# A change to a kernel

A Trainium2 kernel in raw Bass. Each change is traced through the code before it is run; then its result is given, and at the end why.

## The inputs

From the reference program:

~~~python
kernel_name = 'mk_decoder_preln_d2_seqx_r8_617a9c'
~~~

The reference program's inputs, by name, type and shape:

~~~text
x: float32 [8, 256, 128]
ctx_1024: float32 [8, 256, 128]
mask_SxS2_ik0: int32 [256, 256]
L0_attn_A_real: float32 [128]
L0_attn_A_imag: float32 [128]
L0_attn_B: float32 [128, 128]
L0_attn_C: float32 [128, 128]
L0_xattn_Wq: float32 [128, 128]
L0_xattn_bq: float32 [128]
L0_xattn_Wk: float32 [128, 128]
L0_xattn_bk: float32 [128]
L0_xattn_Wv: float32 [128, 128]
L0_xattn_bv: float32 [128]
L0_xattn_Wo: float32 [128, 128]
L0_xattn_bo: float32 [128]
L0_ffn_Wg: float32 [128, 128]
L0_ffn_bg: float32 [128]
L0_ffn_We: float32 [8, 128, 128]
L0_ffn_be: float32 [8, 128]
L1_attn_bv_q: float32 [128]
L1_attn_bv_k: float32 [128]
L1_attn_bv_v: float32 [128]
L1_xattn_Wq: float32 [128, 128]
L1_xattn_bq: float32 [128]
L1_xattn_Wk: float32 [128, 128]
L1_xattn_bk: float32 [128]
L1_xattn_Wv: float32 [128, 128]
L1_xattn_bv: float32 [128]
L1_xattn_Wo: float32 [128, 128]
L1_xattn_bo: float32 [128]
L1_ffn_Wg: float32 [8, 128]
L1_ffn_W1: float32 [8, 256, 128]
L1_ffn_W2: float32 [8, 128, 256]
L1_ffn_W3: float32 [8, 256, 128]
~~~

## The kernel

This version passes the check below. Parts that the changes do not touch are left out, as marked.

~~~python
from contextlib import ExitStack
import concourse.bass as bass
from concourse import mybir
ALU = mybir.AluOpType
ACT = mybir.ActivationFunctionType
AX = mybir.AxisListType
F32 = mybir.dt.float32
BF16 = mybir.dt.bfloat16
I32 = mybir.dt.int32
P = 128
B, S, D = 8, 256, 128
NT = B * S // P
H, HD = 16, 8
E = 8
HID = 256
CAP = B * S // E
# ... lines 17 to 23 left out
SLOT = 16
SLOTS = 2 * B
NTILE = SLOT * SLOTS
LEAD = 24
AT = dict(
# ... lines 29 to 35 left out
    ff_norm=33, ff_apply=35, ff_turn=38, ff_copy=38, ff_logit=41, ff_lcopy=40, ff_max=42, ff_exp=43, ff_hot=43,
    ff_inv=45, ff_hturn=44, ff_hcopy=44, ff_hstore=48, ff_hload=52, ff_mask0=53, ff_mask1=57, ff_mask2=61, ff_mask3=63,
    ff_expert0=64, ff_expert1=64, ff_relu=65, ff_add=64, ff_stats=66,
# ... lines 39 to 45 stand in the diff
            ff_turn=(0, 0), ff_logit=(2, 1), ff_hturn=(2, 0), ff_expert=(0, 1),
            sg_turn=(2, 0), sg_score=(1, None), sg_out=(1, 1), mask=(2, None))
FIRST, END = -60, NTILE + 40
NSSM, NQ, NFF, NSG, NQ1, NMOE = range(6)
NORMS = 6
EARLY = dict(ssm=(0, 8, 4), ctx=(0, 8, 4), k=(0, 5, 4), q=(0, 8, 4))
def due(step, first, count):
    i, left = divmod(step - first, SLOT)
# ... lines 54 to 60 left out
def decoder(nc, a, out):
    ctx = ExitStack()
    with ctx:
        def sb(name, shape, dt=F32):
            return ctx.enter_context(nc.sbuf_tensor(name, shape, dt))
        def sem(name):
            return ctx.enter_context(nc.semaphore(name))
# ... lines 68 to 71 left out
        score_ps = [bank(f"score_ps{i}") for i in range(2)]
        st_ps = [bank(f"st_ps{i}") for i in range(2)]
        pv_ps = bank("pv_ps")
        work_ps = [bank(f"work_ps{i}") for i in range(3)]
        lane_ps, o_ps, t_ps = work_ps[0:2], pv_ps, work_ps[2]
        quad_ps = [o_ps, t_ps]
# ... lines 78 to 91 stand in the diff
        blockf = sb("blockf", [P, P])
        emask = sb("emask", [P, E])
# ... lines 94 to 103 left out
        CQ, CK, CAR, CAI, CSQ, CSK, CV = 0, 2, 4, 5, 6, 7, 8
        sgn = sb("sgn", [P, 4])
        svb = sb("svb", [P, P])
        wg_pad = sb("wg_pad", [P, 248])
# ... lines 108 to 113 left out
        t1, t2 = sb("t1", [P, S]), sb("t2", [P, S])
# ... lines 115 to 117 left out
        z6 = sb("z6", [P, NT, D])
# ... lines 119 to 133 left out
        kraw, qraw = ring("kraw", 2, [P, S]), ring("qraw", 2, [P, S])
# ... lines 135 to 177 left out
        zT6 = oT_all[:, :, :].rearrange("p a (b n) -> p (a b) n", n=P)
        xgT = z_all[:, :, :].rearrange("p a (b n) -> p (a b) n", n=P)
        xg = probs_all[:, 16:24, :].rearrange("p a (b n) -> p (a b) n", n=P)
# ... lines 181 to 200 stand in the diff
        nm8 = sb("nm8", [P, E])
        rs8 = sb("rs8", [P, E])
# ... lines 203 to 205 left out
        def dram(name, shape, dt):
            return nc.dram_tensor(name, shape, dt, kind="Internal").ap()
# ... lines 208 to 214 stand in the diff
        pool_const, pool_step, pool_late = sem("pool_const"), sem("pool_step"), sem("pool_late")
        act_setup, setup_ps, setup_act = sem("act_setup"), sem("setup_ps"), sem("setup_act")
# ... lines 217 to 223 left out
        z_ready = [sem(f"z_ready{i}") for i in range(NORMS)]
# ... lines 225 to 236 left out
        s_psum, s_maxed = sem("s_psum"), sem("s_maxed")
        m_split, mT_psum, m_copied = sem("m_split"), sem("mT_psum"), sem("m_copied")
        m_neg, emx_ready, em_ready = sem("m_neg"), sem("emx_ready"), sem("em_ready")
        st_psum, exp_done = sem("st_psum"), sem("exp_done")
# ... lines 241 to 248 left out
        tanh_done, aw_ready = sem("tanh_done"), sem("aw_ready")
        rows_out = sem("rows_out")
# ... lines 251 to 261 stand in the diff
        up_psum, tanh1_done, hT_ready = sem("up_psum"), sem("tanh1_done"), sem("hT_ready")
        down_psum, y_ready = sem("down_psum"), sem("y_ready")
# ... lines 264 to 272 left out
        SCORE_AT = tuple((pair, qt) for pair in range(8) for qt in range(2))
        def spot(item):
            i, half_ = SPOT[item]
# ... lines 276 to 287 left out
        turn_moe = []
        for src, dst in ((w1n, w1T), (w3n, w3T)):
            turn_moe += [([src[:, i, :] for i in range(4 * j, 4 * j + 4)], dst[:, 4 * j:4 * j + 4, :]) for j in range(4)]
        turn_moe += [([w2n[:, 2 * j + i // 2, P * (i % 2):P * (i % 2) + P] for i in range(4)],
# ... lines 292 to 299 stand in the diff
            return a[n].rearrange("(n o) -> n o", o=1)
        N_SMALL = 13
        @block.sync
        def _(sp):
# ... lines 304 to 315 left out
            sp.dma_start(x_all[:, 2:NT, :], a["x"][1:B].rearrange("b (t p) d -> p (b t) d", p=P)).then_inc(ld_x, 16)
# ... lines 317 to 325 left out
            def store_parts(src_parts, scr, plan, stored):
                slot = 0
                for run in plan:
                    n = len(run)
                    src = src_parts[:, run[0]:run[0] + 1, :].to_broadcast([P, n, S]) if run[0] == run[-1] else \
                        src_parts[:, 0:n, :]
                    sp.dma_start(scr[slot:slot + n].rearrange("s p n -> p s n"), src).then_inc(stored, 16)
# ... lines 333 to 368 left out
            for step in range(FIRST, END):
# ... lines 370 to 390 left out
                if step == AT["moe_load"]:
# ... lines 392 to 394 left out
                    sp.dma_start(w1n[:, :, :], a["L1_ffn_W1"].rearrange("e (t p) c -> p (e t) c", p=P)).then_inc(ld_moe, 16)
                    sp.dma_start(w3n[:, :, :], a["L1_ffn_W3"].rearrange("e (t p) c -> p (e t) c", p=P)).then_inc(ld_moe, 16)
                    sp.dma_start(w2n[:, :, :], a["L1_ffn_W2"].rearrange("e c h -> c e h")).then_inc(ld_moe, 16)
# ... lines 398 to 408 stand in the diff
        def _(pool):
            n = [0]
            def step_(ins):
                n[0] += 1
                ins.then_inc(pool_step, 1)
                pool.wait_ge(pool_step, n[0])
            ts, tt = pool.tensor_scalar, pool.tensor_tensor
            step_(pool.memset(ident[:, :], 0.0))
            step_(pool.affine_select(out=ident[:, :], in_=ident[:, :], compare_op=ALU.not_equal, fill=1.0,
                                     base=0, pattern=[[-1, P]], channel_multiplier=1))
# ... lines 419 to 421 left out
            pool.memset(wg_pad[:, :], 0.0).then_inc(pool_const, 1)
# ... lines 423 to 438 left out
            pool.memset(stk_f[96:128, 0:24 * P], 1.0 + 0x3F80 / float(2 ** 23)).then_inc(pool_const, 1)
            pool.wait_ge(pool_const, 3)
            def constants():
                pool.iota(iota_rev[:, :], pattern=[[-1, P]], base=P, channel_multiplier=0,
                          allow_small_or_imprecise_dtypes=True)
                step_(pool.memset(halfmask[:, :], 0.5))
                for c in (0, 256):
                    ins = pool.affine_select(out=halfmask[:, c:c + P], in_=halfmask[:, c:c + P], compare_op=ALU.is_ge,
                                             fill=0.0, base=0, pattern=[[1, P]], channel_multiplier=-1)
# ... lines 448 to 460 stand in the diff
                                             base=-E * i, pattern=[[-1, E]], channel_multiplier=1))
                step_(pool.tensor_copy(below[:, :].rearrange("p (c e) -> p c e", e=E),
                                       emask[:, :].unsqueeze(1).to_broadcast([P, NT, E])))
                pool.tensor_copy(blockf[:, :], below[:, :])
                step_(pool.tensor_copy(blockb[:, :], below[:, :]))
                pool.affine_select(out=below[:, :].rearrange("p (c e) -> p c e", e=E),
                                   in_=below[:, :].rearrange("p (c e) -> p c e", e=E), compare_op=ALU.is_gt,
                                   fill=0.0, base=0, pattern=[[E, NT], [0, E]], channel_multiplier=-1
# ... lines 469 to 475 left out
            def decayed(b):
                pool.wait_ge(scan_done, b + 1)
                tt(ha[b % 2][:, 0, :], ga[b % 2][:, 0, :], t1[:, :], ALU.mult)
                tt(ha[b % 2][:, 1, :], ga[b % 2][:, 1, :], t2[:, :], ALU.mult).then_inc(h_ready, 1)
            def split(src, parts, done):
# ... lines 481 to 483 left out
                tt(parts[:, 2, :], rest[:, :], parts[:, 1, :], ALU.subtract).then_inc(done, 1)
# ... lines 485 to 492 left out
            def split_max(k):
                pool.wait_ge(s_maxed, SLOT * (k + 1))
# ... lines 495 to 502 left out
                tt(part(2), rest_, part(1), ALU.subtract).then_inc(m_split, 1)
            def masked_part(b):
# ... lines 505 to 507 left out
                tt(em[b % 2][:, :, :, :], mvx[b % 2][:, :, :, :],
                   emx[b % 2][:, :, :].unsqueeze(3).to_broadcast([P, 2, H, 9]), ALU.mult).then_inc(em_ready, 1)
            def add_experts(b):
                pool.wait_ge(relu_done, b + 1)
                tt(xs(b), xs(b), ytmp[b % 2][:, :, :], ALU.add).then_inc(x_ready[NFF], 1)
            def sign_norm(b):
# ... lines 514 to 521 left out
                ins.then_inc(z_ready[NSG], 1)
                pool.wait_ge(z_ready[NSG], b + 1)
# ... lines 524 to 557 left out
            def gather(u):
                pool.indirect_dma_start(out=xg[:, u, :], out_offset=None, in_=zrows[:, :],
                                        in_offset=bass.IndirectOffsetOnAxis(ap=ids[:, u:u + 1], axis=0)
                                        ).then_inc(gathered[u if u < 2 else u // 2 + 1], 16)
            def scatter(u):
                pool.wait_ge(y_ready, u + 1)
                wait(pool, scattered, 32 * (u // 2))
                pool.indirect_dma_start(out=out.rearrange("b s d -> (b s) d"),
                                        out_offset=bass.IndirectOffsetOnAxis(ap=ids[:, u:u + 1], axis=0),
# ... lines 567 to 577 stand in the diff
                scatter(2 * e)
                scatter(2 * e + 1)
# ... lines 580 to 583 left out
        def _(act):
            def copy(o, i):
                return act.activation(o, i, ACT.Copy)
# ... lines 587 to 594 left out
            def turned(i):
                act.wait_ge(setup_ps, i + 1)
                n = len(turn[i][0]) * P
                src, dst = banks[i][:, 0:n].rearrange("p (k n) -> p k n", n=P), turn[i][1]
                if i == 1:
                    src = src.rearrange("p k (h d) -> p k h d", d=HD)
                    dst = dst.rearrange("p k (d h) -> p k h d", d=HD)
                copy(dst, src).then_inc(setup_act, 1)
# ... lines 603 to 607 left out
            act.activation(svs, svrow, ACT.Sign).then_inc(act_setup, 1)
            turned(2)
            def norm_apply(i, b, o):
# ... lines 611 to 614 left out
                ins.then_inc(z_ready[i], 1)
            def z_turned(i, b, o, ps):
                act.wait_ge(zT_psum[i], b + 1)
                copy(o, ps).then_inc(zT_ready[i], 1)
            def context_turned(b):
                act.wait_ge(ctxT_psum, b + 1)
                copy(ctxT[:, b, :], spot("ctx_turn")).then_inc(ctxT_ready, 1)
            def keys(k):
                act.wait_ge(kv_psum, k + 1)
                wait(act, k_split, k - 1)
                act.activation(kraw[k % 2][:, :], spot("kv_mm")[:, 0:S], ACT.Identity,
                               bias=cols[:, CK + k // B:CK + k // B + 1]).then_inc(k_raw, 1)
# ... lines 627 to 629 left out
            def masked_values(b):
                act.wait_ge(mv_psum, b + 1)
                wait(act, em_ready, b - 1)
                copy(mvx[b % 2][:, :, :, :], spot("mv_mm")[:, 0:2 * H * 9]).then_inc(mv_ready, 1)
            def queries(k):
                act.wait_ge(q_psum, k + 1)
                wait(act, q_split, k - 1)
                act.activation(qraw[k % 2][:, :], spot("q_mm"), ACT.Identity,
                               bias=cols[:, CQ + k // B:CQ + k // B + 1]).then_inc(q_raw, 1)
            def maxima_turned(k):
# ... lines 640 to 642 left out
                copy(mT[k % 2][:, :], spot("max_turn")[0:48, :]).then_inc(m_copied, 1)
# ... lines 644 to 646 left out
            def exps(n):
# ... lines 648 to 650 left out
                act.activation(probs[n % 12][:, :, :], st_ps[n % 2][:, :], ACT.Exp, scale=SCALE).then_inc(exp_done, 1)
            def evacuate(n):
                act.wait_ge(pv_done, 2 * n + 2)
                copy(oT_all[:, n % 8, :], pv_ps[:, 0:S]).then_inc(o_evac, 1)
            def attention_turned(k):
# ... lines 656 to 658 left out
                copy(attT[k % 2][:, :], spot("att_turn")).then_inc(attT_ready, 1)
            def logits(b):
                act.wait_ge(lg_psum, b + 1)
                wait(act, hot_ready, b - 1)
                copy(lexp[b % 2][:, :, :], spot("ff_logit")).then_inc(lg_copied, 1)
            def logit_exps(b):
                act.wait_ge(lg_max, b + 1)
                wait(act, lg_exp, b)
                for t in range(2):
                    ins = act.activation(ejunk[:, t, :], lexp[b % 2][:, t, :], ACT.Exp,
                                         bias=lmax[b % 2][:, 2 + t:3 + t], accum_out=lmax[b % 2][:, 4 + t:5 + t])
                ins.then_inc(lg_exp, 1)
            def hot_turned(b):
# ... lines 672 to 675 left out
                copy(hotTb[b % 2][:, :], spot("ff_hturn")[0:E, :]).then_inc(hotT_ready, 1)
# ... lines 677 to 684 left out
            def signs(b):
                act.wait_ge(zT_psum[NSG], b + 1)
                wait(act, sg_psum, b - 1)
                act.activation(kb[b % 2][:, :], spot("sg_turn"), ACT.Sign)
                act.activation(qb[b % 2][:, :], spot("sg_turn"), ACT.Sign, scale=sgn[:, 2:3]).then_inc(zT_ready[NSG], 1)
            def tanhs(b):
                act.wait_ge(sg_psum, b + 1)
# ... lines 692 to 697 stand in the diff
                if 0 <= step < NTILE:
                    exps(step)
# ... lines 700 to 746 left out
                for b in due(step, AT["sg_sign"], B):
                    signs(b)
                for b in due(step, AT["sg_tanh"], B):
# ... lines 750 to 763 stand in the diff
                act.wait_ge(xgT_psum, u + 1)
                copy(xgT[:, u, :], lane_ps[u % 2][:, 0:P]).then_inc(xgT_ready, 1)
            def gated(u):
# ... lines 767 to 769 left out
                act.activation(act1[u % 2], score_ps[u % 2][:, 0:S], ACT.Tanh, scale=0.5).then_inc(tanh1_done, 1)
# ... lines 771 to 778 left out
        def _(pe):
            mm = nc.tensor.matmul
            tr = nc.tensor.transpose
# ... lines 782 to 806 left out
            def z_turn(i, b, z, item):
                pe.wait_ge(z_ready[i], b + 1)
# ... lines 809 to 812 left out
            def drive(b):
                pe.wait_ge(zT_ready[NSSM], b + 1)
                ps = take("ssm_drive", wa_ready, b + 1)
                mm(ps[:, :], wT[:, SB, :], zT_ssm[b % 2], start=True, stop=True).then_inc(w_psum, 1)
# ... lines 817 to 849 left out
            def queries(k):
# ... lines 851 to 853 left out
                mm(ps[:, :], wT[:, WQ + l, :], zT_q[k % 2], start=True, stop=True).then_inc(q_psum, 1)
            def score_tile(n):
# ... lines 856 to 858 left out
                wait(pe, s_maxed, n - 1)
                pair, qt = SCORE_AT[u]
# ... lines 861 to 871 left out
            def st_bias(n):
                wait(pe, exp_done, n - 1)
                mm(st_ps[n % 2][:, :], identb[:, :], mbias[:, n % 2, :].unsqueeze(1).to_broadcast([P, 2, S]),
                   start=True, stop=False)
            def st_tile(n):
# ... lines 877 to 881 left out
                if not masked:
                    wait(pe, exp_done, n - 1)
# ... lines 884 to 888 left out
            def values(n):
                k, q = divmod(n, NQUAD)
                o, i = divmod(q, 2)
                pe.wait_ge(exp_done, 4 * n + 4)
# ... lines 893 to 943 left out
            def hot_turn(b):
                pe.wait_ge(hot_ready, b + 1)
                ps = take("ff_hturn", hotT_ready, b + 1)
                for t in range(2):
                    ins = tr(ps[0:E, P * t:P * t + P], hot[b % 2][:, t, :], ident[:, :])
                ins.then_inc(hotT_psum, 1)
            def experts(b, t):
                ps = take("ff_expert", relu_done, b + 1) if t == 0 else spot("ff_expert")
                y = ps[:, P * t:P * t + P]
                mm(y, hotT[b % 2][:, P * t:P * t + P], b_exp[:, :], start=True, stop=False)
# ... lines 954 to 959 stand in the diff
                mm(ps[:, 0:S], kb[b % 2][:, 0:P], qb[b % 2][:, :], start=True, stop=True)
                mm(ps[:, S:S + P], kb[b % 2][:, P:S], qb[b % 2][:, P:S], start=True, stop=True).then_inc(sg_psum, 1)
            def sign_out(b):
# ... lines 963 to 965 left out
                mm(ps[:, 0:P], w[:, 0:P], v[:, 0, :], start=True, stop=True)
                mm(ps[:, P:2 * P], w[:, P:S], v[:, 0, :], start=True, stop=False)
                mm(ps[:, P:2 * P], w[:, S:384], v[:, 1, :], start=False, stop=True).then_inc(y_psum[NSG], 1)
            for step in range(FIRST, END):
# ... lines 970 to 1018 left out
                    z_turn(NSG, b, z_sg[b % 2], "sg_turn")
                for b in due(step, AT["sg_score"], B):
# ... lines 1021 to 1053 stand in the diff
            pe.wait_ge(pick_ready, 4)
            mm(t_ps[:, 152:153], below[:, :], cum[:, P - 1:P], start=True, stop=True)
            mm(t_ps[:, 160:160 + E], ones[:, :], g[:, 24:24 + E], start=True, stop=True).then_inc(pick_psum, 1)
# ... lines 1057 to 1068 stand in the diff
                    pe.wait_ge(y_ready, u - 1)
                for t in range(2):
                    ins = mm(quad_ps[u % 2][:, 0:P], hT[u % 2][:, t, :], w2T[:, 2 * (u // 2) + t, :],
                             start=(t == 0), stop=(t == 1))
                ins.then_inc(down_psum, 1)
            pe.wait_ge(moe_wT, len(turn_moe))
            def turn_in(u):
# ... lines 1076 to 1081 left out
                tr(lane_ps[u % 2][:, 0:P], xg[:, u, :], ident[:, :]).then_inc(xgT_psum, 1)
# ... lines 1083 to 1102 left out
        def _(dve):
            n = [0]
            def link(ins):
                n[0] += 1
                ins.then_inc(dve_chain, 1)
                dve.wait_ge(dve_chain, n[0])
            ts, tt, stt = dve.tensor_scalar, dve.tensor_tensor, dve.scalar_tensor_tensor
# ... lines 1110 to 1137 left out
            tt(v[M2], v[T1_], v[Z0], ALU.add).then_inc(tab_sq, 1)
# ... lines 1139 to 1169 left out
            def small_weights():
# ... lines 1171 to 1182 left out
                tt(row_parts[:, 2, :, :], row_rest, row_parts[:, 1, :, :], ALU.subtract).then_inc(rows_split, 1)
# ... lines 1184 to 1186 left out
            def mask_bias():
# ... lines 1188 to 1190 left out
                ts(mbias[:, :, :], turned, -1.0, -BIG, ALU.add, ALU.mult).then_inc(mbias_ready, 1)
# ... lines 1192 to 1201 left out
            def residual(i, b, ps):
                dve.wait_ge(y_psum[i], b + 1)
                tt(xs(b), xs(b), ps.rearrange("p (t d) -> p t d", t=2), ALU.add).then_inc(x_ready[i], 1)
# ... lines 1205 to 1207 left out
            def maximum(m):
                k, u = divmod(m, SLOT)
                pair, qt = SCORE_AT[u]
# ... lines 1211 to 1214 left out
                if k < B:
                    dve.tensor_reduce(mx[k % 2][:, qt, 2 * pair:2 * pair + 2], s2, AX.X, ALU.max).then_inc(s_maxed, 1)
                else:
# ... lines 1218 to 1221 left out
                    ins.then_inc(s_maxed, 1)
            def masked_max(b):
                k = B + b
                dve.wait_ge(s_maxed, SLOT * (k + 1))
                wait(dve, em_ready, b - 1)
                ts(emx[b % 2][:, :, :], mx[k % 2][:, :, :], -SCALE, -1.0e-9, ALU.mult, ALU.min).then_inc(m_neg, 1)
            def normalise(k):
# ... lines 1229 to 1239 left out
                tt(a4, t4[:, :, :, 0:HD], r4.unsqueeze(3).to_broadcast([P, 16, 2, HD]), ALU.mult).then_inc(norm_done, 1)
# ... lines 1241 to 1250 left out
            def one_hot(b):
# ... lines 1252 to 1255 left out
                dve.tensor_reduce(hot[b % 2][:, :, :], lhit[:, :, :].rearrange("p t (g e) -> p t e g", e=E),
                                  AX.X, ALU.max).then_inc(hot_ready, 1)
# ... lines 1258 to 1267 left out
            for step in range(FIRST, END):
# ... lines 1269 to 1311 left out
                for b in due(step, AT["sg_add"], B):
                    residual(NSG, b, spot("sg_out"))
# ... lines 1314 to 1357 stand in the diff
            link(dve.tensor_copy(g[:, 5:6], t_ps[:, 148:149]))
            link(ts(cum[:, :], cum[:, :], g[:, 5:6], g[:, 4:5], ALU.add, ALU.is_le))
            link(tt(eq[:, :], eq[:, :], cum[:, :], ALU.mult))
            link(tt(sel[:, :], sel[:, :], eq[:, :], ALU.add))
            dve.wait_ge(gate_exp, 1)
            dve.tensor_tensor_scan(cum[:, :], ones[:, :], sel[:, :], 0.0, ALU.mult, ALU.add)
            link(dve.tensor_tensor_reduce(eq[:, :], ex[:, :], sel[:, :], 1.0, 0.0, ALU.mult, ALU.add, g[:, 22:23]))
            ts(g[:, 24:24 + E], emask[:, :], g[:, 22:23], None, ALU.mult).then_inc(pick_ready, 1)
            dve.wait_ge(pick_psum, 5)
            dve.reciprocal(rs8[:, :], t_ps[:, 160:160 + E])
            link(dve.tensor_copy(g[:, 6:7], t_ps[:, 152:153]))
            link(stt(pos[:, :], cum[:, :], g[:, 6:7], sel[:, :], ALU.add, ALU.mult))
            ts(pos[:, :], pos[:, :], -1.0, None, ALU.add).then_inc(pick_ready, 1)
            dve.wait_ge(pick_psum, 6)
            link(dve.tensor_copy(slot_i[:, :], t_ps[:, 256:384]))
            ts(high_i[:, :], slot_i[:, :], 4, None, ALU.arith_shift_right)
# ... lines 1374 to 1390 stand in the diff
                dve.wait_ge(wslot_ready, u + 1)
                if e >= 2:
# ... lines 1393 to 1395 left out
            for u in range(UNITS):
                dve.wait_ge(ws_psum, u + 1)
                ts(wlog[:, u:u + 1], lane_ps[u % 2][:, S:S + 1], nm8[:, u // 2:u // 2 + 1], None,
                   ALU.add).then_inc(ws_added, 1)
# ... lines 1400 to 1429 left out
~~~

## The check

Each version is built for the chip and then run in the instruction-level simulator with its race detector on. The run must end, and the outputs must be finite and agree with the reference within bounds. A version can fail by a data race, a semaphore race, a deadlock, NaN or inf, wrong values, a read of memory that it has not written, or a refusal by the build. The simulator fills memory that was never written with NaN and refuses most reads of bytes that still belong to an earlier tile. The race detector takes semaphore waits and drains, with what follows from them, as order. Queue order serves between TensorE's matmuls and transposes, except in the row-tile case below; on another engine it does not order a compute instruction's write after an earlier compute instruction's read, whatever the distance. It also counts as data races, when nothing orders them, two engines on one PSUM bank and 32-partition quadrant, reads included; two matmuls from different row tiles of one tiling mode into one bank and quadrant; and two Pool instructions in which different Q7 cores both read or both write the same 16 partitions, the cores being counted from each operand's start partition. A wait on an engine's compute instruction covers its earlier compute instructions. Most reads of SBUF or PSUM bytes last written under another tensor's name are refused, padding included.

## Change 1, to the kernel above

~~~diff
--- before.py
+++ after.py
@@ -39,7 +39,9 @@
     sg_norm=66, sg_turn=74, sg_sign=74, sg_score=76, sg_tanh=77, sg_weight=77, sg_out=83, sg_add=83, sg_stats=85,
     moe_norm=158, moe_apply=165,
     small_read=-52, rows_store=-30, mask_bits=26, mask_turn=32, mask_bias=35,
-    constants=-20, constants_moe=206, moe_load=216,
+    constants=-20, constants_moe=246, moe_load=216,
+    gate_turn0=262, gate_turn1=263, gate_turn2=267, gate_turn3=268,
+    gate_copy0=263, gate_copy1=264, gate_copy2=268, gate_copy3=269,
 )
 SPOT = dict(q_turn=(1, 0), q_mm=(0, 0), max_turn=(0, 0), out_turn=(2, None), att_turn=(0, 0), att_proj=(0, 1),
             ssm_turn=(0, 0), ssm_drive=(1, 0), ssm_read=(1, 1), ctx_turn=(1, 0), kv_mm=(1, None), mv_mm=(0, None),
@@ -78,14 +80,17 @@
         banks = score_ps + st_ps
         def turn_bank(i):
             return (lane_ps + score_ps)[i % 4]
+        GATE = ((range(0, 4), score_ps[0]), (range(4, 8), score_ps[1]), (range(8, 12), st_ps[0]),
+                (range(12, 14), st_ps[1]), (range(14, 16), score_ps[0]))
         ident = sb("ident", [P, P])
         identb = sb("identb", [P, P], BF16)
         ones = sb("ones", [P, P])
         iota_rev = sb("iota_rev", [P, P])
-        iota16 = sb("iota16", [P, 16])
         tokp = sb("tokp", [P, 2])
-        tilec = sb("tilec", [P, NT])
-        digits = sb("digits", [P, 3], I32)
+        tilen = sb("tilen", [P, P])
+        tileb = sb("tileb", [P, P], BF16)
+        signed, room, first = sb("signed", [P, 6]), sb("room", [P, 6]), sb("first", [P, 6])
+        stride, offset = sb("stride", [P, 6, 6]), sb("offset", [P, 6, 6])
         halfmask = sb("halfmask", [P, 384])
         blockb = sb("blockb", [P, P], BF16)
         below = sb("below", [P, P])
@@ -181,20 +186,23 @@
         sc, ex, eq, cum = er[:, 0:P], er[:, P:S], ei[:, 0:P], ei[:, P:S]
         sel, pos = t1[:, 0:P], t1[:, P:S]
         g = sb("g", [P, 64])
-        uthr = sb("uthr", [P, 12], I32)
-        V, DB, F, NF = uthr[:, 0:1], uthr[:, 1:2], uthr[:, 2:5], uthr[:, 5:8]
-        shifted = sb("shifted", [P, 16, 3], I32)
-        cntb = sb("cntb", [P, 4], BF16)
-        cand = [eq, cum, sel]
+        found, tried, base = sb("found", [P, 1]), sb("tried", [P, 6]), sb("base", [P, 6])
+        cntb = sb("cntb", [P, 6], BF16)
+        cand = [eq, cum, sel, pos]
+        upper, lower = kraw[0][:, 0:P], kraw[0][:, P:S]
+        whole, parts_i = kraw[1][:, 0:P], kraw[1][:, P:S].bitcast(I32)
+        key_i, scandj = qraw[0][:, 0:P].bitcast(I32), [qraw[1][:, 0:P], qraw[1][:, P:S]]
         m8 = zT_all[0:1, 7, :]
         probs_b = probs_all[:, :, :].rearrange("p a n -> p (a n)").bitcast(BF16)
-        hot_high = probs_b[:, 0:P * 16].rearrange("p (n k) -> p n k", k=16)
-        hot_low = probs_b[:, P * 16:2 * P * 16].rearrange("p (n k) -> p n k", k=16)
-        place = probs_b[:, 2 * P * 16:4 * P * 16].rearrange("p (v n k) -> p v n k", v=2, k=16)
+        hot_high = probs_b[:, 0:P * 16].rearrange("p (c k e) -> p c k e", c=NT, e=E)
+        hot_low = probs_b[:, P * 16:2 * P * 16].rearrange("p (k n) -> p k n", k=16)
+        place = probs_b[:, 2 * P * 16:4 * P * 16].rearrange("p (v k n) -> p v k n", v=2, k=16)
         slot_i, high_i = ei[:, 0:P].bitcast(I32), t2[:, P:S].bitcast(I32)
-        high_f, low_f = t2[:, 0:P], t1[:, P:S]
-        idpair = sb("idpair", [16, 32 * E])
-        idrows = sb("idrows", [16, E, 16], I32)
+        high_f, low_f = (v_.bitcast(BF16)[:, 0:P] for v_ in (t2[:, 0:P], t1[:, P:S]))
+        idpair = sb("idpair", [P, 2, 16, E], BF16)
+        spread = sb("spread", [P, 2, P], BF16)
+        lowmask = sb("lowmask", [P, 16])
+        idspread, idsum = sb("idspread", [P, 4, 16, E]), sb("idsum", [P, 2, 2, E])
         ids = sb("ids", [P, 2 * E], I32)
         wslot = sb("wslot", [P, 2 * E])
         wlog = sb("wlog", [P, 2 * E])
@@ -208,7 +216,6 @@
         kscr = [dram(f"kscr{i}", (SPLITS, P, S), BF16) for i in range(3)]
         qscr = [dram(f"qscr{i}", (SPLITS, P, S), BF16) for i in range(3)]
         hotscr = [dram(f"hotscr{i}", (E, S), BF16) for i in range(2)]
-        idscr = dram("idscr", (E, CAP), I32)
         zrows = dram("zrows", (B * S, D), F32)
         ld_tab, ld_x0, ld_ssm, ld_qk, ld_vo = sem("ld_tab"), sem("ld_x0"), sem("ld_ssm"), sem("ld_qk"), sem("ld_vo")
         ld_small, ld_x, ld_ff, ld_moe = sem("ld_small"), sem("ld_x"), sem("ld_ff"), sem("ld_moe")
@@ -251,11 +258,11 @@
         zT6_psum, zT6_ready = sem("zT6_psum"), sem("zT6_ready")
         pick_ready, pick_psum = sem("pick_ready"), sem("pick_psum")
         nm_ready, gate_exp = sem("nm_ready"), sem("gate_exp")
-        cnt_ready, tot_psum = sem("cnt_ready"), sem("tot_psum")
+        try_ready, cnt_ready, sign_ready, tot_psum = sem("try_ready"), sem("cnt_ready"), sem("sign_ready"), sem("tot_psum")
         moe_turned, moe_wT = sem("moe_turned"), sem("moe_wT")
         hot_low_ready = sem("hot_low_ready")
-        hot_tiles, id_psum, idrows_ready = sem("hot_tiles"), sem("id_psum"), sem("idrows_ready")
-        ids_stored, ids_ready = sem("ids_stored"), sem("ids_ready")
+        hot_tiles, id_psum, idpair_ready = sem("hot_tiles"), sem("id_psum"), sem("idpair_ready")
+        idspread_psum, ids_ready = sem("idspread_psum"), sem("ids_ready")
         ws_added = sem("ws_added")
         gathered = [sem(f"gathered{i}") for i in range(E + 1)]
         xgT_psum, xgT_ready, ws_psum, wslot_ready = sem("xgT_psum"), sem("xgT_ready"), sem("ws_psum"), sem("wslot_ready")
@@ -292,8 +299,11 @@
                       w2T[:, 4 * j:4 * j + 4, :]) for j in range(4)]
         UNITS = 2 * E
         AHEAD = 7
-        TP = 9
-        DIGITS = [(b, 2) for b in range(29, 0, -2)] + [(0, 1)]
+        TP = 4
+        STRIDES = [7 ** i for i in range(5, -1, -1)]
+        SIGNS = (1.0, 1.0, 1.0, 1.0, -1.0, -1.0)
+        NTRY, NVEC = len(SIGNS), 4
+        NSTEP = 2 * len(STRIDES)
         def row_of(n):
             return a[n].rearrange("(o n) -> o n", o=1)
         def col_of(n):
@@ -398,11 +408,6 @@
             sp.wait_ge(z_ready[NMOE], B)
             sp.dma_start(zrows.rearrange("(t p) d -> p t d", p=P), z6[:, :, :]).then_inc(rows_out, 16)
             sp.dma_start(out.rearrange("b (t p) d -> p (b t) d", p=P), x_all[:, :, :]).then_inc(rows_out, 16)
-            sp.wait_ge(idrows_ready, 1)
-            sp.dma_start(idscr.rearrange("e (h l) -> h e l", l=16), idrows[:, :, :]).then_inc(ids_stored, 16)
-            sp.wait_ge(ids_stored, 16)
-            sp.dma_start(ids[:, :].rearrange("p (e i) -> p e i", i=2), idscr.rearrange("e (p i) -> p e i", i=2)
-                         ).then_inc(ids_ready, 16)
             sp.wait_ge(rows_out, 32)
             sp.wait_ge(scattered, 16 * UNITS)
         @block.gpsimd
@@ -448,13 +453,26 @@
                 ins.then_inc(pool_late, 1)
                 pool.wait_ge(pool_late, 1)
             def constants_moe():
-                pool.iota(iota16[:, :], pattern=[[1, 16]], base=0, channel_multiplier=0,
-                          allow_small_or_imprecise_dtypes=True)
                 pool.iota(tokp[:, :], pattern=[[0, 2]], base=0, channel_multiplier=1,
                           allow_small_or_imprecise_dtypes=True)
-                pool.iota(tilec[:, :], pattern=[[1, NT]], base=0, channel_multiplier=0,
-                          allow_small_or_imprecise_dtypes=True)
-                pool.iota(digits[:, :], pattern=[[1, 3]], base=1, channel_multiplier=0)
+                step_(pool.iota(tilen[:, :].rearrange("p (c e) -> p c e", e=E), pattern=[[1, NT], [0, E]], base=0,
+                                channel_multiplier=0, allow_small_or_imprecise_dtypes=True))
+                pool.tensor_copy(tileb[:, :], tilen[:, :])
+                step_(pool.memset(spread[:, :, :], 1.0))
+                v_ = spread[:, :, :].rearrange("p u (g l) -> p u g l", l=16)
+                step_(pool.affine_select(out=v_, in_=v_, compare_op=ALU.is_ge, fill=0.0, base=0,
+                                         pattern=[[-64, 2], [-8, 8], [0, 16]], channel_multiplier=1))
+                step_(pool.affine_select(out=v_, in_=v_, compare_op=ALU.is_ge, fill=0.0, base=7,
+                                         pattern=[[64, 2], [8, 8], [0, 16]], channel_multiplier=-1))
+                for j, sign_ in enumerate(SIGNS):
+                    pool.memset(room[:, j:j + 1], CAP - 0.5 if sign_ > 0 else 2 * CAP - B * S - 1.0)
+                    pool.memset(signed[:, j:j + 1], sign_)
+                    for i, d in enumerate(STRIDES):
+                        off = (j + 1) * d if sign_ > 0 else 0.5 - (j + 1) * d
+                        pool.memset(offset[:, i, j:j + 1], off)
+                        pool.memset(stride[:, i, j:j + 1], sign_ * d)
+                        if i == 0:
+                            pool.memset(first[:, j:j + 1], off - sign_ * 2.0 ** 15)
                 step_(pool.memset(emask[:, :], 0.0))
                 for i in range(NT):
                     step_(pool.affine_select(out=emask[:, :], in_=emask[:, :], compare_op=ALU.not_equal, fill=1.0,
@@ -567,11 +585,10 @@
                                         in_=ysc[u // 2 % 2][:, u % 2, :], in_offset=None, compute_op=ALU.add,
                                         ).then_inc(scattered, 16)
             pool.wait_ge(hot_low_ready, 1)
-            tt(place[:, 1, 0:E * TP, :].rearrange("p (c e) k -> p c (e k)", e=E),
-               hot_low[:, 0:E * TP, :].rearrange("p (c e) k -> p c (e k)", e=E),
-               tilec[:, 0:TP].unsqueeze(2).to_broadcast([P, TP, E * 16]), ALU.mult).then_inc(hot_tiles, 1)
+            tt(place[:, 1, 0:TP, :], hot_low[:, 0:TP, :], tileb[:, :].unsqueeze(1).to_broadcast([P, TP, P]),
+               ALU.mult).then_inc(hot_tiles, 1)
             pool.wait_ge(rows_out, 32)
-            pool.wait_ge(ids_ready, 16)
+            pool.wait_ge(ids_ready, 1)
             for u in range(AHEAD):
                 gather(u)
             for e in range(E):
@@ -692,6 +709,10 @@
                 wait(act, y_psum[NSG], b - 1)
                 act.activation(aw[b % 2][:, :], spot("sg_score")[:, 0:384], ACT.Tanh,
                                scale=2.0 / float(D) ** 0.5).then_inc(tanh_done, 1)
+            def gate_copy(j):
+                act.wait_ge(zT6_psum, j + 1)
+                tiles, ps = GATE[j]
+                copy(zT6[:, tiles.start:tiles.stop, :], ps[:, 0:P * len(tiles)]).then_inc(zT6_ready, 1)
             for step in range(FIRST, END):
                 if step == 0:
                     act.wait_ge(rows_ld, 48)
@@ -750,14 +771,23 @@
                     tanhs(b)
                 for b in due(step, AT["moe_apply"], B):
                     norm_apply(NMOE, b, z6s(b))
-            for j in range(4):
-                act.wait_ge(zT6_psum, j + 1)
-                copy(zT6[:, 4 * j:4 * j + 4, :], banks[j][:, :]).then_inc(zT6_ready, 1)
+                for j in range(4):
+                    if step == AT[f"gate_copy{j}"]:
+                        gate_copy(j)
+            gate_copy(4)
+            for n in range(NSTEP):
+                key, k = (upper, whole)[n // len(STRIDES)], n % len(STRIDES)
+                f = tried if k > 0 else (first, offset[:, 0, :])[n // len(STRIDES)]
+                act.wait_ge(try_ready, n + 1)
+                with nc.allow_low_precision(reason="a sum of 128 signs is a whole number of at most 8 bits"):
+                    for j in range(NVEC, NTRY):
+                        ins = act.activation(scandj[j - NVEC], key, ACT.Sign, bias=f[:, j:j + 1],
+                                             accum_out=cntb[:, j:j + 1])
+                ins.then_inc(sign_ready, 1)
+                act.wait_ge(moe_turned, n + 1)
+                copy(turn_moe[n][1], turn_bank(n)[:, :].rearrange("p (k n) -> p k n", n=P)).then_inc(moe_wT, 1)
             act.wait_ge(nm_ready, 1)
             act.activation(ex[:, :], sc[:, :], ACT.Exp, bias=g[:, 2:3]).then_inc(gate_exp, 1)
-            for i in range(len(turn_moe)):
-                act.wait_ge(moe_turned, i + 1)
-                copy(turn_moe[i][1], turn_bank(i)[:, :].rearrange("p (k n) -> p k n", n=P)).then_inc(moe_wT, 1)
             act.wait_ge(hot_low_ready, 1)
             act.activation(place[:, 0, :, :], hot_low, ACT.Copy, scale=tokp[:, 0:1]).then_inc(hot_tiles, 1)
             def turned_in(u):
@@ -954,6 +984,24 @@
                 for e in range(E):
                     ins = mm(y, zm[:, e, P * t:P * t + P], w_exp[:, e, :], start=False, stop=(e == E - 1))
                 ins.then_inc(y_psum[NFF], 1)
+            def gate_turn(j):
+                tiles, ps = GATE[j]
+                pe.wait_ge(z_ready[NMOE], tiles.stop // 2)
+                if j == 0:
+                    pe.wait_ge(s_maxed, NTILE)
+                if j == 2:
+                    pe.wait_ge(exp_done, NTILE)
+                if j == 4:
+                    pe.wait_ge(zT6_ready, 1)
+                for k, c in enumerate(tiles):
+                    ins = tr(ps[:, P * k:P * k + P], z6[:, c, :], ident[:, :])
+                ins.then_inc(zT6_psum, 1)
+            def gate_scores(j):
+                pe.wait_ge(zT6_ready, j + 1)
+                for c in GATE[j][0]:
+                    ins = mm(o_ps[:, 0:P], wg_pad[:, 120 - E * c:248 - E * c], zT6[:, c, :], start=(c == 0),
+                             stop=(c == NT - 1))
+                return ins
             def sign_scores(b):
                 pe.wait_ge(zT_ready[NSG], b + 1)
                 ps = take("sg_score", tanh_done, b + 1)
@@ -1021,33 +1069,31 @@
                     sign_scores(b)
                 for b in due(step, AT["sg_out"], B):
                     sign_out(b)
-            pe.wait_ge(z_ready[NMOE], B)
+                for j in range(4):
+                    if step == AT[f"gate_turn{j}"]:
+                        gate_turn(j)
+            for j in range(4):
+                gate_scores(j)
+            gate_turn(4)
+            gate_scores(4).then_inc(pick_psum, 1)
+            pe.wait_ge(ld_moe, 48)
             pe.wait_ge(pool_late, 2)
-            for j in range(4):
-                for k in range(4):
-                    ins = tr(banks[j][:, P * k:P * k + P], z6[:, 4 * j + k, :], ident[:, :])
-                ins.then_inc(zT6_psum, 1)
-            for c in range(NT):
-                if c % 4 == 0:
-                    pe.wait_ge(zT6_ready, c // 4 + 1)
-                ins = mm(o_ps[:, 0:P], wg_pad[:, 120 - E * c:248 - E * c], zT6[:, c, :], start=(c == 0), stop=(c == NT - 1))
-            ins.then_inc(pick_psum, 1)
-            pe.wait_ge(pick_ready, 1)
-            tr(t_ps[0:1, 0:P], g[:, 0:1], ident[:, :]).then_inc(pick_psum, 1)
-            pe.wait_ge(pick_ready, 2)
-            mm(t_ps[:, 128:129], m8[0:1, P:2 * P], ones[0:1, 0:1], start=True, stop=True)
-            mm(t_ps[:, 136:136 + E], ones[0:1, :], m8[0:1, P:P + E], start=True, stop=True).then_inc(pick_psum, 1)
-            pe.wait_ge(ld_moe, 48)
-            for step_ in range(1 + len(DIGITS)):
-                n = 1 if step_ == 0 else 2 ** DIGITS[step_ - 1][1] - 1
-                pe.wait_ge(cnt_ready, step_ + 1)
-                mm(o_ps[:, 256:256 + n], blockb[:, :], cntb[:, 0:n], start=True, stop=True).then_inc(tot_psum, 1)
-                if step_ < len(turn_moe):
-                    if step_ >= 4:
-                        pe.wait_ge(moe_wT, step_ - 3)
-                    for k, src in enumerate(turn_moe[step_][0]):
-                        ins = tr(turn_bank(step_)[:, P * k:P * k + P], src, ident[:, :])
-                    ins.then_inc(moe_turned, 1)
+            for n in range(NSTEP):
+                if n >= 4:
+                    pe.wait_ge(moe_wT, n - 3)
+                for k, src in enumerate(turn_moe[n][0]):
+                    ins = tr(turn_bank(n)[:, P * k:P * k + P], src, ident[:, :])
+                ins.then_inc(moe_turned, 1)
+                pe.wait_ge(cnt_ready, n + 1)
+                pe.wait_ge(sign_ready, n + 1)
+                mm(o_ps[:, 256:256 + NTRY], blockb[:, :], cntb[:, :], start=True, stop=True).then_inc(tot_psum, 1)
+                if n == 0:
+                    pe.wait_ge(pick_ready, 1)
+                    tr(t_ps[0:1, 0:P], g[:, 0:1], ident[:, :]).then_inc(pick_psum, 1)
+                if n == 2:
+                    pe.wait_ge(pick_ready, 2)
+                    mm(t_ps[:, 128:129], m8[0:1, P:2 * P], ones[0:1, 0:1], start=True, stop=True)
+                    mm(t_ps[:, 136:136 + E], ones[0:1, :], m8[0:1, P:P + E], start=True, stop=True).then_inc(pick_psum, 1)
             pe.wait_ge(pick_ready, 3)
             mm(t_ps[:, 144:145], blockf[:, :], g[:, 20:21], start=True, stop=True)
             mm(t_ps[:, 148:149], below[:, :], cum[:, P - 1:P], start=True, stop=True).then_inc(pick_psum, 1)
@@ -1057,12 +1103,14 @@
             pe.wait_ge(pick_ready, 5)
             tr(t_ps[:, 256:384], pos[:, :], ident[:, :]).then_inc(pick_psum, 1)
             pe.wait_ge(hot_tiles, 3)
-            for e in range(E):
-                for c in range(NT):
-                    n = E * c + e
-                    ins = mm(st_ps[0][0:16, 32 * e:32 * e + 32].rearrange("p (v k) -> p v k", v=2), hot_high[:, n, :],
-                             place[:, :, n, :], start=(c == 0), stop=(c == NT - 1))
+            for c in range(NT):
+                ins = mm(st_ps[0][:, 0:S].rearrange("p (v k e) -> p v k e", v=2, e=E), hot_high[:, c, :, :].rearrange("p k e -> p (k e)"),
+                         place[:, :, :, E * c:E * c + E], start=(c == 0), stop=(c == NT - 1))
             ins.then_inc(id_psum, 1)
+            pe.wait_ge(idpair_ready, 1)
+            for u in range(2):
+                ins = mm(st_ps[1][:, S * u:S * u + S], spread[:, u, :], idpair[:, :, :, :], start=True, stop=True)
+            ins.then_inc(idspread_psum, 1)
             def down(u):
                 pe.wait_ge(hT_ready, u + 1)
                 if u >= 2:
@@ -1314,44 +1362,53 @@
                 for b in due(step, AT["sg_stats"], B):
                     stats_after(NSG, b)
             dve.wait_ge(pool_late, 2)
-            for k, (b, _) in enumerate(DIGITS):
-                ts(shifted[:, k, :], digits[:, :], b, None, ALU.logical_shift_left)
+            dve.tensor_reduce(lowmask[:, :], ident[:, :].rearrange("p (j l) -> p l j", l=16), AX.X, ALU.max)
             dve.wait_ge(pick_psum, 1)
             link(dve.tensor_copy(sc[:, :], o_ps[:, 0:P]))
-            dve.tensor_reduce(g[:, 0:1], sc[:, :], AX.X, ALU.max).then_inc(pick_ready, 1)
-            dve.wait_ge(pick_psum, 2)
-            link(dve.tensor_reduce(m8[0:1, 0:E], t_ps[0:1, 0:P].rearrange("p (c e) -> p e c", e=E), AX.X, ALU.max))
-            ts(m8[0:1, P:2 * P].rearrange("p (c e) -> p c e", e=E), m8[0:1, 0:E].unsqueeze(1).to_broadcast([1, NT, E]),
-               -1.0, None, ALU.mult).then_inc(pick_ready, 1)
-            dve.wait_ge(pick_psum, 3)
-            dve.tensor_copy(nm8[:, :], t_ps[:, 136:136 + E])
-            dve.tensor_copy(g[:, 2:3], t_ps[:, 128:129]).then_inc(nm_ready, 1)
-            room = float(CAP) - 0.5
-            ts(eq[:, :], sc[:, :], 0.0, None, ALU.is_ge, ALU.add, accum_out=cntb[:, 0:1]).then_inc(cnt_ready, 1)
-            dve.wait_ge(tot_psum, 1)
-            link(ts(V, o_ps[:, 256:257], room, -1.0, ALU.is_lt, ALU.mult))
-            width = 2 ** DIGITS[0][1] - 1
-            link(tt(F[:, 0:width], shifted[:, 0, 0:width], V.to_broadcast([P, width]), ALU.bitwise_xor))
-            for k, (b, bits) in enumerate(DIGITS):
-                width = 2 ** bits - 1
-                for j in range(width):
-                    ins = ts(cand[j], sc[:, :], F[:, j:j + 1].bitcast(F32), None, ALU.is_ge, ALU.add,
-                             accum_out=cntb[:, j:j + 1])
+            dve.memset(found[:, :], -2.0 ** 15)
+            link(ts(key_i, sc[:, :].bitcast(I32), 31, 1, ALU.arith_shift_right, ALU.logical_shift_right))
+            link(tt(key_i, key_i, sc[:, :].bitcast(I32), ALU.bitwise_xor))
+            link(ts(parts_i, key_i, 16, None, ALU.arith_shift_right))
+            dve.tensor_copy(upper, parts_i).then_inc(try_ready, 1)
+            def meanwhile(m):
+                if m == 0:
+                    dve.tensor_reduce(g[:, 0:1], sc[:, :], AX.X, ALU.max).then_inc(pick_ready, 1)
+                if m == 1:
+                    dve.wait_ge(pick_psum, 2)
+                    link(dve.tensor_reduce(m8[0:1, 0:E], t_ps[0:1, 0:P].rearrange("p (c e) -> p e c", e=E), AX.X, ALU.max))
+                if m == 2:
+                    ts(m8[0:1, P:2 * P].rearrange("p (c e) -> p c e", e=E),
+                       m8[0:1, 0:E].unsqueeze(1).to_broadcast([1, NT, E]), -1.0, None, ALU.mult).then_inc(pick_ready, 1)
+                if m == 3:
+                    link(ts(key_i, key_i, 65535, None, ALU.bitwise_and))
+                if m == 4:
+                    dve.tensor_copy(lower, key_i)
+                if m == 7:
+                    dve.wait_ge(pick_psum, 3)
+                    dve.tensor_copy(nm8[:, :], t_ps[:, 136:136 + E])
+                    dve.tensor_copy(g[:, 2:3], t_ps[:, 128:129]).then_inc(nm_ready, 1)
+            for m in range(NSTEP):
+                half_, k = divmod(m, len(STRIDES))
+                key = (upper, whole)[half_]
+                f = tried if k > 0 else (first, offset[:, 0, :])[half_]
+                dve.wait_ge(try_ready, m + 1)
+                for j in range(NVEC):
+                    ins = ts(cand[j], key, f[:, j:j + 1], None, ALU.is_ge, ALU.add, accum_out=cntb[:, j:j + 1])
                 ins.then_inc(cnt_ready, 1)
-                if k + 1 < len(DIGITS):
-                    after = 2 ** DIGITS[k + 1][1] - 1
-                    tt(NF[:, 0:after], shifted[:, k + 1, 0:after], V.to_broadcast([P, after]), ALU.bitwise_xor)
-                dve.wait_ge(tot_psum, k + 2)
-                link(ts(g[:, 44:44 + width], o_ps[:, 256:256 + width], room, None, ALU.is_ge, ALU.add, accum_out=g[:, 47:48]))
-                link(ts(DB, g[:, 47:48], float(2 ** b), None, ALU.mult))
-                if k + 1 < len(DIGITS):
-                    tt(V, V, DB, ALU.bitwise_xor)
-                    link(tt(F[:, 0:after], NF[:, 0:after], DB.to_broadcast([P, after]), ALU.bitwise_xor))
-                else:
-                    link(tt(V, V, DB, ALU.bitwise_xor))
-            thr = V.bitcast(F32)
-            ts(sel[:, :], sc[:, :], thr, None, ALU.is_gt, ALU.add, accum_out=g[:, 20:21])
-            link(ts(eq[:, :], sc[:, :], thr, None, ALU.is_equal))
+                if k + 1 < len(STRIDES):
+                    stt(base[:, :], signed[:, :], found[:, 0:1], offset[:, k + 1, :], ALU.mult, ALU.add)
+                meanwhile(m)
+                dve.wait_ge(tot_psum, m + 1)
+                link(stt(g[:, 40:46], o_ps[:, 256:256 + NTRY], 1.0, room[:, :], ALU.mult, ALU.is_ge, accum_out=g[:, 47:48]))
+                if k + 1 < len(STRIDES):
+                    stt(tried[:, :], stride[:, k, :], g[:, 47:48], base[:, :], ALU.mult, ALU.add).then_inc(try_ready, 1)
+                link(stt(found[:, :], g[:, 47:48], float(STRIDES[k]), found[:, :], ALU.mult, ALU.add))
+                if m == len(STRIDES) - 1:
+                    link(ts(whole, upper, found[:, 0:1], 65536.0, ALU.subtract, ALU.mult))
+                    dve.memset(found[:, :], 0.0)
+                    tt(whole, whole, lower, ALU.add).then_inc(try_ready, 1)
+            ts(sel[:, :], whole, found[:, 0:1], None, ALU.is_gt, ALU.add, accum_out=g[:, 20:21])
+            link(ts(eq[:, :], whole, found[:, 0:1], None, ALU.is_equal))
             dve.tensor_tensor_scan(cum[:, :], ones[:, :], eq[:, :], 0.0, ALU.mult, ALU.add).then_inc(pick_ready, 1)
             dve.wait_ge(pick_psum, 4)
             ts(g[:, 4:5], t_ps[:, 144:145], -1.0, float(CAP), ALU.mult, ALU.add)
@@ -1374,17 +1431,25 @@
             link(ts(slot_i[:, :], slot_i[:, :], 15, None, ALU.bitwise_and))
             dve.tensor_copy(high_f, high_i[:, :])
             link(dve.tensor_copy(low_f, slot_i[:, :]))
-            every = iota16[:, :].unsqueeze(1).to_broadcast([P, P, 16])
-            tt(hot_low, low_f.unsqueeze(2).to_broadcast([P, P, 16]), every, ALU.is_equal).then_inc(hot_low_ready, 1)
-            tt(hot_high, high_f.unsqueeze(2).to_broadcast([P, P, 16]), every, ALU.is_equal)
+            for k in range(16):
+                ins = ts(hot_low[:, k, :], low_f, float(k), None, ALU.is_equal)
+            ins.then_inc(hot_low_ready, 1)
+            for k in range(16):
+                ts(hot_high[:, :, k, :], high_f.rearrange("p (c e) -> p c e", e=E), float(k), None, ALU.is_equal)
             dve.wait_ge(hot_low_ready, 1)
-            tt(place[:, 1, E * TP:P, :].rearrange("p (c e) k -> p c (e k)", e=E),
-               hot_low[:, E * TP:P, :].rearrange("p (c e) k -> p c (e k)", e=E),
-               tilec[:, TP:NT].unsqueeze(2).to_broadcast([P, NT - TP, E * 16]), ALU.mult).then_inc(hot_tiles, 1)
+            tt(place[:, 1, TP:16, :], hot_low[:, TP:16, :], tileb[:, :].unsqueeze(1).to_broadcast([P, 16 - TP, P]),
+               ALU.mult).then_inc(hot_tiles, 1)
             dve.wait_ge(id_psum, 1)
-            link(dve.tensor_copy(idpair[:, :], st_ps[0][0:16, 0:32 * E]))
-            pair = idpair[:, :].rearrange("p (e v k) -> p e v k", v=2, k=16)
-            stt(idrows[:, :, :], pair[:, :, 1, :], float(P), pair[:, :, 0, :], ALU.mult, ALU.add).then_inc(idrows_ready, 1)
+            tt(idpair[:, :, :, :].rearrange("p v k e -> p (v k) e"),
+               st_ps[0][:, 0:S].rearrange("p (n e) -> p n e", e=E),
+               emask[:, :].unsqueeze(1).to_broadcast([P, 32, E]), ALU.mult).then_inc(idpair_ready, 1)
+            dve.wait_ge(idspread_psum, 1)
+            link(tt(idspread[:, :, :, :], st_ps[1][:, :].rearrange("p (n l e) -> p n l e", n=4, e=E),
+                    lowmask[:, :].unsqueeze(1).unsqueeze(3).to_broadcast([P, 4, 16, E]), ALU.mult))
+            link(dve.tensor_reduce(idsum[:, :, :, :].rearrange("p u v e -> p (u v) e"),
+                                   idspread[:, :, :, :].rearrange("p n l e -> p n e l"), AX.X, ALU.add))
+            stt(ids[:, :].rearrange("p (e u) -> p u e", u=2), idsum[:, :, 1, :], float(P), idsum[:, :, 0, :],
+                ALU.mult, ALU.add).then_inc(ids_ready, 1)
             def weigh(u):
                 e = u // 2
                 dve.wait_ge(down_psum, u + 1)
~~~

### Trace

1. Hunks in order.
 - AT: `constants_moe` 206→246; eight gate steps added (262..269).
 - Buffers: `GATE` on score_ps/st_ps; `tilen`, `tileb`, `signed`, `room`, `first`, `stride`, `offset`; views `upper`, `lower`, `whole`, `key_i`, `scandj` over kraw/qraw; hot/place relaid; `idpair`, `spread`, `lowmask`, `idspread`, `idsum`.
 - Semaphores: `try_ready`, `sign_ready`, `idpair_ready`, `idspread_psum` in; `idrows_ready`, `ids_stored` out; `idscr` out.
 - Constants: TP 4, STRIDES 7^5..1, SIGNS, NSTEP 12.
 - Sync: the ids round trip is gone.
 - Pool: new constants, place share, `ids_ready` 1.
 - ACT: gate copies in the loop, sign counts, weight copies interleaved.
 - PE: gate turns in the loop, scores, 12 search steps, id matmuls.
 - DVE: key search, hot build, ids.

2. Gate timing. B=8, NTILE=256. `moe_apply` runs at 165+16b: b=1 at 181, b=6 at 261, b=7 at 277. `gate_turn` waits `z_ready[NMOE]` at `tiles.stop // 2` = 2, 4, 6, 7, 8. Step 268 needs b=6 (ACT step 261), and j=4 is after the loop, so each wait points at earlier work. The copies at 263, 264, 268 and 269 need PE steps 262, 263, 267 and 268. END is 296. No cycle appears.

3. Are the gate banks free? score_ps waits `s_maxed, NTILE`; both branches of `maximum` increment once, 256 in all. st_ps waits `exp_done, NTILE`. GATE[4] reuses score_ps[0] after `zT6_ready` 1, when ACT has read it. Closed.

4. zT6 overlays oT_all: could a copy overwrite rows still to be turned? Evacuation n writes slot n%8, two per k. k=12 leaves slots 0,1, k=13 2,3, k=14 4,5, k=15 6,7. Copy 0 takes slots 0,1, copy 1 2,3, copy 2 4,5, copy 3 slot 6, copy 4 slot 7. Copy 3 waits on PE step 268, relative step 28 of k=15. Attention must finish before the norm (ff_norm=33 in layer 0), and the turn is several stages earlier; its exact AT line is left out. A wait on a PE instruction covers its earlier ones, so the order holds if the turn is at or before step 268. No printed line contradicts that.

5. `gate_scores(0)` writes o_ps = pv_ps after the PE loop. The evacuations read pv_ps on ACT; the last batch's turn and projection in the PE loop depend on them, and ACT's fifth `zT6_ready` follows its loop. wg_pad's final writer is left out; `pool_late` now comes after the scores, but wg_pad's memset is a setup instruction and PE has waited on much later work. Nothing printed makes a fault here.

6. Turns move ahead of the `cnt_ready` wait. Turn 0 writes lane_ps[0]; could DVE still read a work bank? The last residual feeds stats, then ACT apply b=7, then `z_ready[NMOE]` 8, which PE waits in `gate_turn(4)`. ACT's loop reads are covered by `zT6_ready` 5. Turns 2 and 3 use score_ps after copies 4 and 1. Turn 4 waits `moe_wT` 1. len(turn_moe)=12=NSTEP.

7. kraw/qraw reuse. DVE writes qraw[0] and kraw[1] after `dve.wait_ge(pool_late, 2)`, now at Pool step 246. Queries for k=15 must be split before its scores at about 240−24=216, so the wait covers Pool's reads, and ACT's writes behind them. At step 206 it might not have. ACT's scandj writes follow `try_ready` 1, which carries this. Closed.

8. Search arithmetic. `key_i` becomes x XOR 0x7fffffff for negatives, in signed order. The Trainium skill states logical shifts and XOR exact on the 32-bit raw lane. `upper` is −32768..32767. Six tries per stride reach 6·(7^5+..+1)=117648, above 65535. For j=4,5 the bias is −found+0.5−(j+1)d, never giving sign 0; the total is 2·count−2048, and count≥256 is total≥−1536, tested against 512−2048−1=−1537. Positive tries use 255.5. A partition sum is at most 128 in magnitude, exact in bf16. `first` is off−sign·2^15, right for found=−2^15. Next trial: sign·found+offset[k+1]+sign·d·hits, correct for both signs.

9. Second half. whole=(upper−found)·65536+lower. Entries above the chosen upper are ≥65536, below are negative, equal ones exact. Since count(upper>found)<256, the threshold lies in 0..65535. Rounding of large entries cannot cross it.

10. Search synchronisation, trips 0, 5, 6, 11. DVE waits `try_ready` m+1, counts, increments `cnt_ready`; ACT increments `sign_ready`; PE waits both, then tot. Rewriting `tried`, `cntb`, `cand` and scandj follows tot_psum, hence both engines' reads. `base` is covered by the linked g compare. `found` is linked before reuse; at m=5 the memset follows the linked subtract, and the seventh `try_ready` is on the later add. Trip 11 increments nothing and none is awaited. o_ps is reread only after the next `cnt_ready`.

11. `meanwhile`: m=0 gives pick_ready 1; PE n=0 answers pick_psum 2 after its tot; m=1 reads t_ps linked; m=2 gives pick_ready 2 before DVE waits tot 3; PE n=2 then writes t_ps. m=7 reads t_ps with pick_psum 3; PE's next t_ps write waits pick_ready 3. `lower` at m=4 is used at m=5, after links. `ex` waits nm_ready after ACT's loop, and DVE waits gate_exp later. No deadlock.

12. Hot layout. probs_b: 2048+2048+4096 bf16, same extent. low_f lies over pos, rewritten only after pick_psum 6. Values −1..15, 0..127 and tiles 0..15 are exact in bf16. hot_low_ready sits on the last of 16 writes; DVE's hot_tiles covers hot_high. Pool's own tileb copy is covered by the following `step_`.

13. Ids. out[(kh e'),v,kl,e] sums tokens; emask keeps e=e' because p%8==e. spread selects p in 64u+8g..+7, so row (g,l) holds high=8u+g. lowmask keeps kl=p%16, giving slot 128u+p. Old order was 2p+i, but weights are recomputed from gathered rows, so unit 2e+u needs only the set. Value 128·tile+token converts exactly to int32.

14. Is the four-axis operand `[P, 4, 16, E]` legal on DVE? It has three free axes like `normalise`'s `[P, 16, 2, HD]`, and PSUM is only one of its inputs, as the Trainium skill requires. st_ps[0] and st_ps[1] were released by zT6_ready 3 and 4. The two spread matmuls use disjoint columns and neither accumulates. Every id wait has one increment source; hot_tiles asks for all three.

15. Builder side. Growth is about 2.5 KiB per partition; the total cannot be formed. Two net semaphores are added. ACT's bf16 sum is inside `allow_low_precision`; DVE's form existed. `accum_out` on `stt` is new among the printed lines; no printed rule refuses it.

16. Weighing: no certain fault. The riskiest access is the early zT6 write over oT_all, closed by `act.wait_ge(zT6_psum, j + 1)` behind PE's earlier turns, with exact turn step left out. Next are the kraw/qraw views, closed by `pool_late` 2 at step 246. A pass is forecast.

Verdict before the run: it passes the check (chance of passing: 76 in 100).

### Result

The version passed the check. It also gave the right result on a Trainium2 chip.

## Why change 1 passed

A near version failed with a data race:

~~~text
RaceCondition: Single-core race (core 0)
READ(found) without proper synchronization with prior op WRITE(found) which is DVE instruction #1152, but this READ is only synchronized with DVE instructions through #1151.
Prior Instruction I-8600 : DVE Memset out=[dt.float32@found_set:[[1, 128], [1, 1]]] mode=Const constant=3338665984 
[cut]
~~~

From that version to this one:

~~~diff
--- before.py
+++ after.py
@@ -1366,9 +1366,9 @@
             dve.wait_ge(pick_psum, 1)
             link(dve.tensor_copy(sc[:, :], o_ps[:, 0:P]))
+            dve.memset(found[:, :], -2.0 ** 15)
             link(ts(key_i, sc[:, :].bitcast(I32), 31, 1, ALU.arith_shift_right, ALU.logical_shift_right))
             link(tt(key_i, key_i, sc[:, :].bitcast(I32), ALU.bitwise_xor))
             link(ts(parts_i, key_i, 16, None, ALU.arith_shift_right))
             dve.tensor_copy(upper, parts_i).then_inc(try_ready, 1)
-            dve.memset(found[:, :], -2.0 ** 15)
             def meanwhile(m):
                 if m == 0:
~~~

The weakest place is the first value of `found`. Its first reader is `stt(base[:, :], signed[:, :], found[:, 0:1], offset[:, k + 1, :], ALU.mult, ALU.add)` in trip 0. It follows `dve.wait_ge(try_ready, m + 1)`, which waits only on `dve.tensor_copy(upper, parts_i).then_inc(try_ready, 1)`.

In the passing version `dve.memset(found[:, :], -2.0 ** 15)` stands before that copy and three linked operations. The check's rule that a wait on an engine's compute instruction covers its earlier compute instructions therefore takes in the memset, first at `link(ts(key_i, ...))`.

The near version issued the memset after the copy. The message says the memset is DVE instruction #1152 and the read is synchronized only through #1151. #1151 is likely the `upper` copy and the read likely the `base` operation; the message names neither. The semaphore had already been raised by the earlier instruction, so queue order alone was left.

The later reset, `dve.memset(found[:, :], 0.0)`, precedes the add that raises `try_ready` to 7, which trip 6 awaits. The VectorE page says a same-engine read after a write is not safe without a semaphore, but that one intervening operation removed the stale read. Four counts intervene here, so harm on the chip is doubtful (not run).

The trace in hindsight. Step 10 decided the search's order, but for `found` it closed only the linked updates and the reset at m=5. It never traced the initial memset of `found`, the place where the near version broke. Its "Trip 11 increments nothing" is false: trip 11 raises `cnt_ready`, `sign_ready` and `tot_psum` to 12 and awaits `try_ready` 12; of these four only `try_ready` gets no increment. The other counts hold on recount: 117648, -1537, twelve turns, growth of 2532 bytes.

Steps 4, 5 and 7 rested on left-out lines: the last attention turn, the final writer of `wg_pad`, and the step of the last query split. The pass settles those doubts for the checker, along with the four-axis operand of step 14 and the `accum_out` on `stt` of step 15.

To carry over. When a DVE operation initialises a scalar that a later DVE operation reads, and the reader waits on a semaphore that a DVE compute instruction raises, check that the initialising write was issued no later than that instruction. A write placed just after that instruction is not covered, although it stands before the wait.
